# A change to a kernel

A Trainium2 kernel in Tile for eight cores. Each change is traced through the code before it is run; then its result is given, and at the end why.

## The inputs

From the reference program:

~~~python
kernel_name = 'mk_xattn_ffn_d2_seqx_r4_a006cb'
~~~

The reference program's inputs, by name, type and shape, before any split over the cores:

~~~text
x: bfloat16 [4, 512, 512]
ctx_1024: bfloat16 [4, 512, 256]
fside_BxSx2_0: bfloat16 [4, 512, 2]
L0_xattn_Wq: bfloat16 [128, 256]
L0_xattn_bq: bfloat16 [128]
L0_xattn_Wk: bfloat16 [128, 256]
L0_xattn_bk: bfloat16 [128]
L0_ffn_gate_w: bfloat16 [8, 512]
L0_ffn_gate_proj: bfloat16 [8, 352, 512]
L0_ffn_up_proj: bfloat16 [8, 352, 512]
L0_ffn_down_proj: bfloat16 [8, 512, 352]
L1_xattn_Wq: bfloat16 [512, 512]
L1_xattn_Wkv: bfloat16 [256, 1024]
L1_xattn_Wout: bfloat16 [512, 512]
L1_xattn_bout: bfloat16 [512]
L1_ffn_Wg: bfloat16 [1408, 512]
L1_ffn_Wu: bfloat16 [1408, 512]
L1_ffn_Wd: bfloat16 [512, 1408]
L1_ffn_Wr: bfloat16 [8, 512]
L1_ffn_Ag: bfloat16 [8, 16, 512]
L1_ffn_Bg: bfloat16 [8, 1408, 16]
L1_ffn_Au: bfloat16 [8, 16, 512]
L1_ffn_Bu: bfloat16 [8, 1408, 16]
L1_ffn_Ad: bfloat16 [8, 16, 1408]
L1_ffn_Bd: bfloat16 [8, 512, 16]
~~~

## The kernel

This version passes the check below. Parts that the changes do not touch are left out, as marked.

~~~python
import numpy as np
import concourse.bass as bass
from concourse import mybir
BF = mybir.dt.bfloat16
FH = mybir.dt.float16
F32 = mybir.dt.float32
U32 = mybir.dt.uint32
A = mybir.AluOpType
AF = mybir.ActivationFunctionType
X = mybir.AxisListType.X
EPS = 1e-5
CORES = [list(range(8))]
FO = (0, 128, 224)
def input_shard_spec():
    return {
        "x": (("core_a", "core_b"), "hbm", None),
        "ctx_1024": (("core_a", "core_b"), None, None),
        "fside_BxSx2_0": (("core_a", "core_b"), None, None),
    }
def _const_table():
    f = 10000.0 ** (-np.arange(4, dtype=np.float64) / 4)
    fk = np.tile(np.concatenate([f, f]), (128, 1))
    iota8 = np.tile(np.arange(8), (128, 1))
    rows = (np.arange(128) >= 32).astype(np.float32)[:, None]
    return np.concatenate([fk, iota8, rows, np.eye(128)], axis=1).astype(np.float32)
def kernel(tc, ins, outs):
    nc = tc.nc
    V, S, G, T, D = nc.vector, nc.scalar, nc.gpsimd, nc.tensor, nc.sync
    from contextlib import ExitStack
    es = ExitStack()
    with es:
        cst = es.enter_context(tc.sbuf_pool(name="cst", bufs=1))
        wrk = es.enter_context(tc.sbuf_pool(name="wrk", bufs=2))
        ps = es.enter_context(tc.psum_pool(name="ps", bufs=1))
        es0 = ExitStack()
        w0w = es0.enter_context(tc.sbuf_pool(name="w0w", bufs=1))
        def ct(shape, dt, name):
            return cst.tile(shape, dt, name=name)
        PB = {"s": 3, "gu": 2, "acc": 1, "aacc": 1, "av": 1}
        def bank(tag, name, shape=None, dt=F32):
            return ps.tile(shape or [128, 512], dt, name=name, tag=tag, bufs=PB[tag])
        RB = {"pe": 6, "rp": 2, "l12": 2, "l3": 2, "l4": 2}
        def r1k(name, tag, dt=FH, shape=None):
            return wrk.tile(shape or [128, 512], dt, name=name, tag=tag, bufs=RB[tag])
        TB = {"lT12": 4, "lT3": 2, "lT4": 4}
        ET = mybir.EngineType
# ... lines 47 to 60 left out
        S.dma_start(out=bqk[:, 0:1], in_=ins["L0_xattn_bq"].rearrange("(p o) -> p o", o=1))
        S.dma_start(out=bqk[:, 1:2], in_=ins["L0_xattn_bk"].rearrange("(p o) -> p o", o=1))
        S.dma_start(out=xt[0][:], in_=ins["x"][0, 0:128, :])
        S.dma_start(out=xt[1][:], in_=ins["x"][0, 128:256, :])
        S.dma_start(out=tab[:], in_=tab_d[:, :])
        S.dma_start(out=pos[:, 0:4, :], in_=ins["fside_BxSx2_0"][0].rearrange("(j p) c -> p j c", p=128))
        S.activation(out=warm[:], in_=mhalf[:], func=AF.Exp)
# ... lines 68 to 81 left out
        wkv = wrk.tile([128, 2, 1024], BF, name="wkv", tag="wkvo", bufs=1)
# ... lines 83 to 91 left out
        bnat = [
            cst.tile([128, 8, 176], BF, name="bgn"),
            cst.tile([128, 8, 176], BF, name="bun"),
            cst.tile([128, 8, 64], BF, name="bdn"),
        ]
        for c in range(4):
            r = slice(c * 704, (c + 1) * 704)
            q = slice(c * 1024, (c + 1) * 1024)
            gT.append(w0w.tile([128, 4, 704], BF, name=f"gT{c}"))
            uT.append(w0w.tile([128, 4, 704], BF, name=f"uT{c}"))
            d01.append(w0w.tile([128, 2, 1024], BF, name=f"d01_{c}"))
            d2.append(w0w.tile([128, 1, 1024], BF, name=f"d2_{c}"))
# ... lines 104 to 114 left out
        identH = ct([128, 128], FH, "identH")
# ... lines 116 to 122 left out
        def rope_angles():
# ... lines 124 to 130 left out
            MAGIC = 12582912.0
# ... lines 132 to 138 left out
        def rope_tables():
            S.activation(out=warm[:], in_=mhalf[:], func=AF.Silu)
            S.activation(out=sc[:], in_=kk1[:], func=AF.Sin)
            G.tensor_copy(C16[:], sc[:, 0].unsqueeze(3).to_broadcast([128, 6, 8, 2]))
            G.tensor_scalar(out=nS8[:], in0=sc[:, 1], scalar1=-1.0, scalar2=None, op0=A.mult)
        def ln_stats(src, nm):
            st = wrk.tile([128, 6], F32, name="st_" + nm, tag="st_" + nm, bufs=1)
            mv = wrk.tile([128, 2], F32, name="mv_" + nm, tag="mv_" + nm, bufs=1)
            ve = wrk.tile([128, 1], F32, name="ve_" + nm, tag="ve_" + nm, bufs=1)
            rs = wrk.tile([128, 1], F32, name="rs_" + nm, tag="rs_" + nm, bufs=1)
            V.bn_stats(out=st[:], in_=src)
            V.bn_aggr(out=mv[:], in_=st[:])
            V.tensor_scalar_add(ve[:], mv[:, 1:2], EPS)
            G.tensor_tensor(out=rs[:], in0=ve[:], in1=mhalf[:], op=A.pow)
            return mv, rs
        def ln_apply(src, dst, stats):
            mv, rs = stats
            V.tensor_scalar(out=dst, in0=src, scalar1=mv[:, 0:1], scalar2=rs[:], op0=A.subtract, op1=A.mult)
        def layernorm(src, dst, nm):
            ln_apply(src, dst, ln_stats(src, nm))
        def top2(lg, nm):
            t8 = wrk.tile([128, 8], F32, name="t8" + nm, tag="t8" + nm[0])
            ix = wrk.tile([128, 8], U32, name="ix" + nm, tag="ix" + nm[0])
            ixf = wrk.tile([128, 2], F32, name="ixf" + nm, tag="ixf" + nm[0])
            oh = wrk.tile([128, 2, 8], F32, name="oh" + nm, tag="oh" + nm[0])
            V.max(out=t8[:], in_=lg)
            V.max_index(out=ix[:], in_max=t8[:], in_values=lg)
            V.tensor_copy(ixf[:], ix[:, 0:2])
            for s in range(2):
                V.tensor_scalar(out=oh[:, s, :], in0=iota8, scalar1=ixf[:, s : s + 1], scalar2=None, op0=A.is_equal)
            return t8, oh
        def transposed(src, nm, tag, eng, ltag):
            p = bank(tag, "tp" + nm, [128, 4, 128], FH)
            for k in range(4):
                T.transpose(p[:, k, :], src[:, k * 128 : (k + 1) * 128], identH[:])
            dst = wrk.tile([128, 4, 128], FH, name="lT" + nm, tag=ltag, bufs=TB[ltag])
            if eng is S:
                S.copy(dst[:], p[:])
            else:
                V.tensor_copy(dst[:], p[:])
            return dst
        gates = {}
        def gate_act(pg, F, tanh, key):
            g = gates[key] = wrk.tile([128, 2, 128], FH, name="ga", tag="ga", bufs=6)
            S.activation(
                out=g[:, 0:F], in_=pg[:, 0, 0:F], func=AF.Tanh if tanh else AF.Silu, scale=0.5 if tanh else 1.0
            )
        def gate_mul(pg, F, tanh, key):
            g = gates.pop(key)
            if tanh:
                V.scalar_tensor_tensor(
                    out=g[:, 0:F], in0=g[:, 0:F], scalar=1.0, in1=pg[:, 0, 0:F], op0=A.add, op1=A.mult
                )
            return g
        xr = [ct([128, 512], F32, f"xr{t}") for t in range(2)]
        l2T, twB, twZ = [], [], []
        TANH = {(0, 0): False, (0, 1): True, (1, 0): False, (1, 1): False}
        def router0(t):
            p = bank("gu", "rt", [128, 8])
            for k in range(4):
                T.matmul(p[:], lhsT=l2T[t][:, k, :], rhs=rwT[:, k, 0:8], start=k == 0, stop=k == 3)
            yield
            lg = wrk.tile([128, 8], F32, name="lg", tag="lg")
            V.tensor_copy(lg[:], p[:])
            t8, oh = top2(lg[:], f"r{t}")
            c = 0.25 if TANH[0, t] else 0.5
            w2 = wrk.tile([128, 2], F32, name="w2", tag="w2")
            ee = wrk.tile([128, 1], F32, name="ee", tag="ee")
            V.tensor_tensor(out=ee[:], in0=t8[:, 0:1], in1=t8[:, 1:2], op=A.subtract)
            S.activation(out=ee[:], in_=ee[:], func=AF.Tanh, scale=0.5)
            for k, sg in ((0, c), (1, -c)):
                V.tensor_scalar(out=w2[:, k : k + 1], in0=ee[:], scalar1=sg, scalar2=c, op0=A.mult, op1=A.add)
            tw = wrk.tile([128, 8], F32, name="tw", tag="tw")
            twh = wrk.tile([128, 8], FH, name="twh", tag="twh")
            V.tensor_scalar(out=tw[:], in0=oh[:, 0, :], scalar1=w2[:, 0:1], scalar2=None, op0=A.mult)
            V.scalar_tensor_tensor(out=twh[:], in0=oh[:, 1, :], scalar=w2[:, 1:2], in1=tw[:], op0=A.mult, op1=A.add)
            yield
            yield
# ... lines 217 to 219 left out
            for e4 in range(2):
                p = bank("gu", "twb", [128, 4, 128])
                for ei in range(4):
                    e = e4 * 4 + ei
                    T.matmul(
                        p[:, ei, :],
                        lhsT=twh[:, e : e + 1].to_broadcast([128, 128]),
                        rhs=identH[:],
                        start=True,
                        stop=True,
                    )
                S.copy(twB[t][:, e4 * 4 : e4 * 4 + 4, :], p[:])
            V.tensor_scalar(out=twZ[t][:], in0=twB[t][:], scalar1=rowm, scalar2=None, op0=A.mult)
        Kx = ct([128, 8, 512], FH, "Kx")
        Vx = ct([128, 4, 32, 17], BF, "Vx")
        Qz = [ct([128, 8, 4, 128], FH, f"Qz{t}") for t in range(2)]
        krx = [ct([128, 32, 32], FH, f"krx{j}") for j in range(2)]
        qrx = [ct([128, 32, 32], FH, f"qrx{t}") for t in range(2)]
        def rope_steps(p, j, dst):
            ra = r1k("ra", "rp")
            rb = r1k("rb", "rp")
            V.tensor_tensor(
                out=ra[:].rearrange("p (h d) -> p h d", h=32),
                in0=p[:].rearrange("p (h d) -> p h d", h=32),
                in1=C16[:, j].rearrange("p a b -> p (a b)").unsqueeze(1).to_broadcast([128, 32, 16]),
                op=A.mult,
            )
            yield
            pv = p[:].rearrange("p (h d two) -> p h d two", h=32, two=2)
            rv = rb[:].rearrange("p (h d two) -> p h d two", h=32, two=2)
            for o, s in ((0, nS8[:, j]), (1, S8[:, j])):
                V.tensor_tensor(
                    out=rv[:, :, :, o], in0=pv[:, :, :, 1 - o], in1=s.unsqueeze(1).to_broadcast([128, 32, 8]), op=A.mult
                )
            yield
            V.tensor_tensor(
                out=dst[:, :, 0:16],
                in0=ra[:].rearrange("p (h d) -> p h d", h=32),
                in1=rb[:].rearrange("p (h d) -> p h d", h=32),
                op=A.add,
            )
            yield
        LIMIT = 200.0
        kn = ct([128, 4, 32], BF, "kn")
        knm = ct([128, 1], BF, "knm")
        kmax = ct([1, 1], F32, "kmax")
        def norms(src, dst):
            sq = r1k("sq", "rp", BF, [128, 32, 16])
            G.tensor_tensor(out=sq[:], in0=src[:, :, 0:16], in1=src[:, :, 0:16], op=A.mult)
            for w in (8, 4, 2):
                G.tensor_tensor(out=sq[:, :, 0:w], in0=sq[:, :, 0:w], in1=sq[:, :, w : 2 * w], op=A.add)
            G.tensor_tensor(out=dst, in0=sq[:, :, 0], in1=sq[:, :, 1], op=A.add)
        def top_norm(col, out, tag):
            p = bank(tag, "tn", [1, 128])
            T.matmul(p[:], lhsT=col, rhs=identB[:], start=True, stop=True)
            V.tensor_reduce(out=out, in_=p[:], axis=X, op=A.max)
        unsafe = {}
        def check(t, tag):
            qn = wrk.tile([128, 1], BF, name="qn", tag="qn")
            qmax = wrk.tile([1, 1], F32, name="qmax", tag="qmax")
            qs = wrk.tile([128, 32], BF, name="qs", tag="qs")
            norms(qrx[t], qs[:])
            yield
            yield
            yield
            if t == 0:
                V.tensor_reduce(out=knm[:], in_=kn[:].rearrange("p j h -> p (j h)"), axis=X, op=A.max)
                top_norm(knm[:], kmax[:], tag)
            V.tensor_reduce(out=qn[:], in_=qs[:], axis=X, op=A.max)
            top_norm(qn[:], qmax[:], tag)
            flag = unsafe[t] = wrk.tile([1, 1], U32, name="flag", tag="flag")
            V.tensor_scalar(
                out=flag[:], in0=qmax[:], scalar1=kmax[:], scalar2=LIMIT * LIMIT, op0=A.mult, op1=A.is_ge
            )
            yield
        def place_queries(t, tag):
            p = bank(tag, "qxp", [128, 8, 128], FH)
            for g in range(8):
                T.transpose(p[:, g, :], qrx[t][:, 4 * g : 4 * g + 4, :].rearrange("p h u -> p (h u)"), identH[:])
            yield
            yield
            for gh in range(2):
                for i in range(4):
                    r = slice(32 * i, 32 * i + 32)
                    gs = slice(gh * 4, gh * 4 + 4)
                    V.tensor_copy(Qz[t][r, gs, i, :], p[r, gs])
                    if i % 2:
                        yield
        def shift_queries(t, tag):
            f = nc.values_load(unsafe[t][0:1, 0:1], engines=(ET.PE, ET.DVE), min_val=0, max_val=1)
            with tc.If(f > 0):
                for g in range(8):
                    for i in range(4):
                        r = slice(32 * i, 32 * i + 32)
                        p = bank("s", "S")
                        T.matmul(p[:], lhsT=Qz[t][r, g, i, :], rhs=Kx[r, g, :], start=True, stop=True)
                        mx = wrk.tile([128, 1], F32, name="mx", tag="mx", bufs=4)
                        V.tensor_reduce(out=mx[:], in_=p[:], axis=X, op=A.max)
                        V.tensor_scalar(
                            out=qrx[t][:, 4 * g + i, 16:17], in0=mx[:], scalar1=-1.0 / 256, scalar2=None, op0=A.mult
                        )
                for _ in place_queries(t, tag):
                    pass
        def clear_keys():
            G.memset(Vx[:, :, :, 16:17], 1.0)
            for j in range(2):
                G.memset(krx[j][:, :, 17:32], 0.0)
                G.memset(krx[j][:, :, 16:17], 256.0)
        def clear_queries():
            for t in range(2):
                tc.keep_in_program_order(G.memset(qrx[t][:, :, 16:32], 0.0))
                for g in range(8):
                    tc.keep_in_program_order(G.memset(Qz[t][:, g], 0.0))
        def vals(j, tag="av"):
            p = bank(tag, "vv")
            for c in range(2):
                T.matmul(
                    p[:],
                    lhsT=ctxT[:, c, j * 128 : (j + 1) * 128],
                    rhs=wkv[:, c, 512:1024],
                    start=c == 0,
                    stop=c == 1,
                )
            S.copy(Vx[:, j, :, 0:16], p[:].rearrange("p (h d) -> p h d", h=32))
        kps = {}
        def keys_mm(j):
            p = kps[j] = bank("av" if j % 2 else "aacc", "kk")
            for c in range(2):
                T.matmul(
                    p[:],
                    lhsT=ctxT[:, c, j * 128 : (j + 1) * 128],
                    rhs=wkv[:, c, 0:512],
                    start=c == 0,
                    stop=c == 1,
                )
        def keys_t(j):
            p = bank("av" if j % 2 else "aacc", "kxp", [128, 8, 128], FH)
            for g in range(8):
                T.transpose(
                    p[:, g, :], krx[j % 2][:, 4 * g : 4 * g + 4, :].rearrange("p h u -> p (h u)"), identH[:]
                )
            S.copy(Kx[:, :, j * 128 : (j + 1) * 128], p[:])
        bgT = ct([128, 1408], BF, "bgT")
        buT = ct([128, 1408], BF, "buT")
        bdT = ct([128, 512], BF, "bdT")
        def lora_b():
            srts = {}
            def sort(n_):
                src, na = bnat[n_], NA[n_]
                srts[n_] = wrk.tile([128, 11, 128], BF, name="srt", tag="srt", bufs=2)
                tc.keep_in_program_order(
                    G.tensor_copy(
                        srts[n_][:, 0:na, :].rearrange("p a (e r) -> p a e r", e=8),
                        src[:].rearrange("p e (a r) -> p a e r", a=na),
                    )
                )
            NA = (11, 11, 4)
            sort(0)
            sort(1)
            yield
            for n_, dst in enumerate((bgT, buT, bdT)):
                na = NA[n_]
                dv = dst[:].rearrange("p (q a) -> p a q", a=na)
                for a0 in range(0, na, 4):
                    an = min(4, na - a0)
                    p = bank("aacc", "bt", [128, 4, 128], BF)
                    for a in range(an):
                        T.transpose(p[:, a, :], srts[n_][:, a0 + a, :], identB[:])
                    yield
                    S.copy(dv[:, a0 : a0 + an, :], p[:, 0:an, :])
                    yield
                    yield
                if n_ == 0:
                    sort(2)
        GROUPS0, last_mm = [], [None]
        for e in range(0, 8, 2):
            GROUPS0 += [[(e, 0), (e, 1)], [(e + 1, 0), (e + 1, 1)], [(e, 2), (e + 1, 2)]]
        def ffn0(t, tags):
            acc = bank("acc", f"acc0_{t}")
            N = len(GROUPS0)
            pgs, hws = {}, {}
            n = 0
            for k in range(N + 3):
                if k < N:
                    pg = pgs[k] = bank(tags[k % len(tags)], "gu0", [128, 2, 2, 128])
                    for gi, w in ((0, gT), (1, uT)):
                        for fi, (e, c) in enumerate(GROUPS0[k]):
                            f0 = (e % 2) * 352 + FO[c]
                            for d in range(4):
                                T.matmul(
                                    pg[:, gi, fi, :],
                                    lhsT=w[e // 2][:, d, f0 : f0 + 128],
                                    rhs=l2T[t][:, d, :],
                                    start=d == 0,
                                    stop=d == 3,
                                )
                        if gi == 1:
                            gate_act(pg, 2, TANH[0, t], ("f0", t, k))
                        yield
                if 1 <= k <= N:
                    i = k - 1
                    sg = gate_mul(pgs[i], 2, TANH[0, t], ("f0", t, i))
                    e0, c0_ = GROUPS0[i][0]
                    hu = wrk.tile([128, 2, 128], FH, name="hu", tag="hu", bufs=2)
                    twv = (
                        twZ[t][:, e0 : e0 + 2, :]
                        if c0_ == 2
                        else twB[t][:, e0 : e0 + 1, :].to_broadcast([128, 2, 128])
                    )
                    V.tensor_tensor(out=hu[:], in0=pgs[i][:, 1], in1=twv, op=A.mult)
                    hws[i] = wrk.tile([128, 2, 128], BF, name="hw", tag="hw", bufs=4)
                    V.tensor_tensor(out=hws[i][:], in0=sg[:], in1=hu[:], op=A.mult)
                if k >= 3:
                    i = k - 3
                    for fi, (e, c) in enumerate(GROUPS0[i]):
                        q, o = e // 2, (e % 2) * 512
                        w = d01[q][:, c, o : o + 512] if c < 2 else d2[q][:, 0, o : o + 512]
                        T.matmul(acc[:], lhsT=hws[i][:, fi, :], rhs=w, start=n == 0, stop=n == 23)
                        n += 1
                yield
            V.tensor_tensor(out=xr[t][:], in0=acc[:], in1=xr[t][:], op=A.add)
        ans = {}
        def att_prep(t, prep):
            l3 = r1k(f"l3_{t}", "l3")
            st = ln_stats(xr[t][:], f"c{t}")
            for _ in range(5):
                yield
            ln_apply(xr[t][:], l3[:], st)
            yield
            G.tensor_tensor(out=xr[t][:], in0=xr[t][:], in1=boutb[:], op=A.add)
            yield
            p = bank(prep, f"tpc{t}", [128, 4, 128], FH)
            for k in range(4):
                T.transpose(p[:, k, :], l3[:, k * 128 : (k + 1) * 128], identH[:])
            yield
            l3T = wrk.tile([128, 4, 128], FH, name=f"lTc{t}", tag="lT3", bufs=2)
            V.tensor_copy(l3T[:], p[:])
            yield
            p = bank(prep, "qq")
            for d in range(4):
                T.matmul(p[:], lhsT=l3T[:, d, :], rhs=wqn[:, d, :], start=d == 0, stop=d == 3)
            yield
            yield
            yield
            yield from rope_steps(p, 4 + t, qrx[t])
            yield from place_queries(t, prep)
            yield from check(t, prep)
        def att_units(t):
            an = ans[t] = r1k(f"an{t}", "l3")
            anv = an[:].rearrange("p (h d) -> p h d", h=32)
            pes, avs = {}, {}
            def values(u):
                g, j = u // 4, u % 4
                if u % 16 == 0:
                    avs[g // 4] = bank("av", f"av{t}", [128, 16, 17])
                av, pe = avs[g // 4], pes.pop(u)
                for i in range(4):
                    h = 4 * g + i
                    T.matmul(
                        av[:, h % 16, :],
                        lhsT=pe[:, i * 128 : (i + 1) * 128],
                        rhs=Vx[:, j, h, :],
                        start=(h % 16 == 0 and j == 0),
                        stop=j == 3,
                        skip_group_check=True,
                    )
                if u % 16 == 15:
                    gh = u // 16
                    rd = wrk.tile([128, 16], F32, name="rd", tag="rd")
                    V.reciprocal(out=rd[:], in_=av[:, :, 16])
                    V.tensor_tensor(
                        out=anv[:, gh * 16 : gh * 16 + 16, :],
                        in0=av[:, :, 0:16],
                        in1=rd[:].unsqueeze(2).to_broadcast([128, 16, 16]),
                        op=A.mult,
                    )
            for u in range(32):
                g, j = u // 4, u % 4
                p = bank("s", "S")
                T.matmul(
                    p[:],
                    lhsT=Kx[:, g, j * 128 : (j + 1) * 128],
                    rhs=Qz[t][:, g].rearrange("p i q -> p (i q)"),
                    start=True,
                    stop=True,
                )
                pes[u] = r1k("pe", "pe", BF)
                S.activation(out=pes[u][:], in_=p[:], func=AF.Exp, scale=0.25)
                if u >= 2:
                    values(u - 2)
                yield
            values(30)
            values(31)
        def att_end(t):
            an = ans[t]
            yield
            p = bank("av", f"tpn{t}", [128, 4, 128], FH)
            for k in range(4):
                T.transpose(p[:, k, :], an[:, k * 128 : (k + 1) * 128], identH[:])
            yield
            anT = wrk.tile([128, 4, 128], FH, name=f"lTn{t}", tag="lT3", bufs=2)
            V.tensor_copy(anT[:], p[:])
            yield
            p = bank("av", "po")
            for d in range(4):
                T.matmul(p[:], lhsT=anT[:, d, :], rhs=wout[:, d, :], start=d == 0, stop=d == 3)
            yield
            yield
            V.tensor_tensor(out=xr[t][:], in0=p[:], in1=xr[t][:], op=A.add)
            yield
        GROUPS1 = [(0, 1), (2, 3), (4, 5), (6, 7), (8, 9), (10,)]
        l4Ts, mTs, xas = {}, {}, {}
        def ffn1_prep(t, prep):
            l4 = r1k(f"l4_{t}", "l4")
            st = ln_stats(xr[t][:], f"d{t}")
            for _ in range(5):
                yield
            ln_apply(xr[t][:], l4[:], st)
            yield
            p = bank(prep, f"tpd{t}", [128, 4, 128], FH)
            for k in range(4):
                T.transpose(p[:, k, :], l4[:, k * 128 : (k + 1) * 128], identH[:])
            yield
            l4T = l4Ts[t] = wrk.tile([128, 4, 128], FH, name=f"lTd{t}", tag="lT4", bufs=4)
            V.tensor_copy(l4T[:], p[:])
            yield
        def ffn1_route(t, prep):
            l4T = l4Ts[t]
            p = bank(prep, "rt1", [128, 8])
            for k in range(4):
                T.matmul(p[:], lhsT=l4T[:, k, :], rhs=rwT[:, k, 8:16], start=k == 0, stop=k == 3)
            yield
            lg = wrk.tile([128, 8], F32, name="lg1", tag="lg1")
            V.tensor_copy(lg[:], p[:])
            nm = wrk.tile([128, 1], F32, name="nm", tag="nm")
            ex = wrk.tile([128, 8], F32, name="ex", tag="ex")
            sx = wrk.tile([128, 1], F32, name="sx", tag="sx")
            pr = wrk.tile([128, 2], F32, name="pr", tag="pr")
            mk = wrk.tile([128, 4, 8], FH, name="mk", tag="mk")
            t8, oh = top2(lg[:], f"s{t}")
            V.tensor_scalar_mul(nm[:], t8[:, 0:1], -1.0 if TANH[1, t] else -0.5)
            V.tensor_copy(mk[:, 0, :], oh[:, 0, :])
            V.tensor_tensor(out=mk[:, 1, :], in0=oh[:, 1, :], in1=oh[:, 0, :], op=A.subtract)
            yield
            yield
            yield
            mx16 = r1k("mx16", "l4", shape=[128, 4, 8, 16])
            V.tensor_copy(mx16[:, 0:2], mk[:, 0:2].unsqueeze(3).to_broadcast([128, 2, 8, 16]))
            yield
            yield
            p = bank(prep, "mkp", [128, 4, 128], FH)
            for s in range(2):
                T.transpose(p[:, s, :], mx16[:, s].rearrange("p e r -> p (e r)"), identH[:])
            yield
            mT = mTs[t] = wrk.tile([128, 4, 128], FH, name="mT", tag="lT4", bufs=4)
            V.tensor_copy(mT[:, 0:2], p[:, 0:2])
            xa = xas[t] = wrk.tile([128, 2, 2, 128], FH, name="xa", tag="xa")
            px = bank(prep, "xap", [128, 2, 128]) if prep != "aacc" else bank("acc", "xap", [128, 2, 128])
            for gi, w in ((0, agT), (1, auT)):
                for d in range(4):
                    T.matmul(px[:, gi, :], lhsT=w[:, d, :], rhs=l4T[:, d, :], start=d == 0, stop=d == 3)
            yield
            for s in range(2):
                V.scalar_tensor_tensor(
# ... lines 584 to 586 left out
                    in1=mT[:, s : s + 1, :].to_broadcast([128, 2, 128]),
                    op0=A.mult,
                    op1=A.mult,
                )
            yield
            if TANH[1, t]:
                S.activation(out=ex[:], in_=t8[:], func=AF.Exp, bias=nm[:], scale=1.0, accum_out=sx[:])
                yield
                yield
            else:
                S.activation(out=ex[:], in_=t8[:], func=AF.Tanh, bias=nm[:], scale=0.5)
                yield
                yield
                e2 = wrk.tile([128, 8], F32, name="e2", tag="e2")
                V.tensor_scalar(out=e2[:], in0=ex[:], scalar1=-1.0, scalar2=1.0, op0=A.mult, op1=A.add)
                V.reciprocal(out=e2[:], in_=e2[:])
                V.scalar_tensor_tensor(out=ex[:], in0=ex[:], scalar=1.0, in1=e2[:], op0=A.add, op1=A.mult)
                V.tensor_reduce(out=sx[:], in_=ex[:], axis=X, op=A.add)
            V.reciprocal(out=sx[:], in_=sx[:])
# ... lines 606 to 621 left out
        def ffn1(t, tags, ob, acct, aacct, lag, ntanh):
            l4T = l4Ts[t]
            N = len(GROUPS1)
            gus, hbs, hss = {}, {}, {}
            accs = []
            def open_acc():
                accs.append(bank(acct, f"acc1_{t}"))
                accs.append(bank(aacct, f"aacc{t}", [128, 2, 128]))
            def base(g):
# ... lines 631 to 645 left out
                hbs[g] = wrk.tile([128, 2, 128], BF, name="hb", tag="hb", bufs=6)
                hss[g] = wrk.tile([128, 2, 2, 128], BF, name="hs", tag="hs", bufs=6)
# ... lines 648 to 661 left out
            def mul(g, k):
                F = len(GROUPS1[g])
                a = gate_mul(gus[g], F, g < ntanh, ("f1", t, g, k))
                dst = hbs[g][:, 0:F] if k == 0 else hss[g][:, 0:F, k - 1, :]
                V.scalar_tensor_tensor(
                    out=dst,
                    in0=a[:, 0:F],
                    scalar=2.0 if ntanh and g >= ntanh else 1.0,
                    in1=gus[g][:, 1, 0:F],
                    op0=A.mult,
                    op1=A.mult,
                )
            def down(g):
                if not accs:
                    open_acc()
                for fi, f in enumerate(GROUPS1[g]):
                    T.matmul(
# ... lines 679 to 681 left out
                        start=f == 0,
                        stop=False,
                        skip_group_check=True,
                    )
# ... lines 686 to 694 left out
            if lag == 1:
                for g in range(N + 2):
# ... lines 697 to 712 left out
                    yield
            else:
                for g in range(N + 5):
                    if ok(g):
# ... lines 717 to 731 left out
                    yield
            acc, aacc = accs
            dm = wrk.tile([128, 2, 128], BF, name="dm", tag="dm")
            V.tensor_tensor(out=dm[:], in0=aacc[:], in1=mTs[t][:, 2:4, :], op=A.mult)
            yield
            for s in range(2):
                T.matmul(acc[:], lhsT=dm[:, s, :], rhs=bdT[:], start=False, stop=s == 1, skip_group_check=True)
            yield
            V.scalar_tensor_tensor(
                out=ob, in0=acc[:], scalar=0.5 if ntanh else 1.0, in1=xr[t][:], op0=A.mult, op1=A.add
            )
        def run(*gens, until=None, steps=10**6):
            live = [[g, n, 0] for g, n in gens]
            for _ in range(steps):
                if not live:
                    return
                k = min(live, key=lambda v: (v[2] + 1) / v[1])
                try:
                    next(k[0])
                    k[2] += 1
                except StopIteration:
                    live.remove(k)
                    if k[0] is until:
                        return
        def chain(*gs):
            for g in gs:
                yield from g
        WgT = WuT = agT = auT = WdT = adT = every = wout = None
        def late_out():
            nonlocal wout
            wout = wrk.tile([128, 4, 512], BF, name="wout", tag="wkvo", bufs=1)
            D.dma_start(out=wout[:], in_=ins["L1_xattn_Wout"].rearrange("(k p) n -> p k n", p=128))
        def late_weights():
            nonlocal WgT, WuT, agT, auT, WdT, adT, every
            es0.close()
            late = es.enter_context(tc.sbuf_pool(name="late", bufs=1, reuse_waits="tile"))
            WgT = late.tile([128, 4, 1408], BF, name="WgT")
            WuT = late.tile([128, 4, 1408], BF, name="WuT")
            agT = late.tile([128, 4, 128], BF, name="agT")
            auT = late.tile([128, 4, 128], BF, name="auT")
            WdT = late.tile([128, 11, 512], BF, name="WdT")
            adT = late.tile([128, 11, 128], BF, name="adT")
            every = [late.tile([128, 8, 512], BF, name=f"every{t}") for t in range(2)]
            D.dma_start(out=agT[:], in_=ins["L1_ffn_Ag"].rearrange("e r d -> (e r) d"), transpose=True)
            D.dma_start(out=auT[:], in_=ins["L1_ffn_Au"].rearrange("e r d -> (e r) d"), transpose=True)
            D.dma_start(out=WgT[:], in_=ins["L1_ffn_Wg"][:, :], transpose=True)
            D.dma_start(out=WuT[:], in_=ins["L1_ffn_Wu"][:, :], transpose=True)
            D.dma_start(out=WdT[:], in_=ins["L1_ffn_Wd"][:, :], transpose=True)
            D.dma_start(out=adT[:], in_=ins["L1_ffn_Ad"].rearrange("e r d -> (e r) d"), transpose=True)
        def gather(t, ob):
            with tc.collective(replica_groups=CORES, shared_outs=[every[t][:]], sems=1) as cc:
                (recv,) = cc.sems
                cc.remote_dma_broadcast_einops(every[t][:], ob, remote_sem=recv, repeat="R p f -> S p R f")
                cc.wait_inc(recv, 16, acquire=[every[t][:]])
            with tc.If(nc.sync.partition_id() == 0):
                D.dma_start(
                    out=outs[0].rearrange("b (h t p) d -> t p (b h) d", h=2, t=2)[t], in_=every[t][:]
                )
# ... lines 790 to 796 left out
        with tc.manual_schedule(engines={ET.PE, ET.Activation, ET.DVE}):
            clear_keys()
            V.tensor_copy(bqkf[:], bqk[:])
            sa = [ln_stats(xt[0][:], "a0")]
            l1 = [r1k(f"l1_{t}", "l12") for t in range(2)]
            for w, b, dst in ((wq0, 0, qT), (wk0, 1, kT)):
                p = bank("gu", "qk")
                for c in range(2):
                    T.matmul(p[:], lhsT=w[:, c, :], rhs=ctxT[:, c, :], start=c == 0, stop=c == 1)
                if b == 0:
                    V.tensor_scalar(out=dst[:], in0=p[:], scalar1=bqkf[:, 0:1], scalar2=None, op0=A.add)
                else:
                    S.activation(out=dst[:], in_=p[:], func=AF.Identity, bias=bqkf[:, 1:2], scale=1.0)
            V.tensor_copy(identH[:], identF)
            ln_apply(xt[0][:], l1[0][:], sa[0])
            V.tensor_copy(identB[:], identF)
            P0, dg, sums, mxs = [], [], [], []
            def energy(i):
                p = bank("s", "en")
                T.matmul(p[:], lhsT=qT[:, i * 128 : (i + 1) * 128], rhs=kT[:], start=True, stop=True)
                mx = wrk.tile([128, 1], F32, name="mx", tag="mx", bufs=4)
                V.tensor_reduce(out=mx[:], in_=p[:], axis=X, op=A.max, negate=True)
                P0.append(r1k(f"P0_{i}", "pe"))
                sums.append(wrk.tile([128, 1], F32, name="ss", tag="ss", bufs=4))
                S.activation(out=P0[i][:], in_=p[:], func=AF.Exp, bias=mx[:], scale=1.0, accum_out=sums[i][:])
            def diag(i):
                V.reciprocal(out=sums[i][:], in_=sums[i][:])
                dg.append(ct([128, 128], FH, f"dg{i}"))
                V.tensor_scalar(out=dg[i][:], in0=identH[:], scalar1=sums[i][:], scalar2=None, op0=A.mult)
            energy(0)
            energy(1)
            l1T.append(transposed(l1[0], "a0", "gu", S, "lT12"))
            energy(2)
            keys_mm(0)
            diag(0)
            sa.append(ln_stats(xt[1][:], "a1"))
            energy(3)
            vals(0)
            p = bank("gu", "rwp", [128, 4, 16], BF)
            for k in range(4):
                T.transpose(p[:, k, :], rw[:, k * 128 : (k + 1) * 128], identB[0:16, 0:16])
            diag(1)
            diag(2)
            ln_apply(xt[1][:], l1[1][:], sa[1])
            diag(3)
            V.tensor_copy(rwT[:], p[:])
            l1T.append(transposed(l1[1], "a1", "gu", S, "lT12"))
            for j in range(4):
                p = bank("s", "at")
                for i in range(4):
                    T.matmul(
# ... lines 848 to 853 left out
                if j == 0:
                    S.copy(attT[:, j, :], p[:])
                    rope_angles()
                elif j == 2:
                    S.copy(attT[:, j, :], p[:])
                else:
                    V.tensor_copy(attT[:, j, :], p[:])
            rope_tables()
            xm = []
            for t in range(2):
                xm.append(bank("acc" if t == 0 else "gu", "xm"))
                for j in range(4):
                    T.matmul(xm[t][:], lhsT=l1T[t][:, j, :], rhs=attT[:, j, :], start=j == 0, stop=j == 3)
            vals(1)
            vals(2, "s")
            vals(3, "s")
            l2 = [r1k(f"l2_{t}", "l12") for t in range(2)]
            V.tensor_tensor(out=xr[0][:], in0=xm[0][:], in1=xt[0][:], op=A.add)
            sb0 = ln_stats(xr[0][:], "b0")
            V.tensor_tensor(out=xr[1][:], in0=xm[1][:], in1=xt[1][:], op=A.add)
            ln_apply(xr[0][:], l2[0][:], sb0)
            keys_mm(1)
            l2T.append(transposed(l2[0], "b0", "gu", S, "lT12"))
            r0, f00 = router0(0), ffn0(0, ["s"])
            next(r0)
            next(f00)
            next(f00)
            sb1 = ln_stats(xr[1][:], "b1")
            clear_queries()
            next(r0)
            next(f00)
            next(f00)
            next(f00)
            ln_apply(xr[1][:], l2[1][:], sb1)
            for _ in r0:
                pass
            def l0_rest():
                l2T.append(transposed(l2[1], "b1", "gu", S, "lT12"))
                yield
                yield from rope_steps(kps[0], 0, krx[0])
                norms(krx[0], kn[:, 0])
                yield
                yield
                keys_t(0)
                yield
                yield
                yield from router0(1)
                keys_mm(2)
                for j in range(1, 4):
                    yield
                    yield from rope_steps(kps[j], j, krx[j % 2])
                    norms(krx[j % 2], kn[:, j])
                    yield
                    yield
                    keys_t(j)
                    yield
                    yield
                    if j == 1:
                        keys_mm(3)
            rest = l0_rest()
            run((f00, 33), (rest, 36), steps=69)
            for _ in rest:
                pass
            late_out()
            f01 = ffn0(1, ["gu", "gu", "s", "gu", "gu", "s"] + ["gu"] * 6)
            run((f00, 3), (f01, 6), until=f00)
            S.activation(out=warm[:], in_=mhalf[:], func=AF.Exp)
            p0, lb = att_prep(0, "av"), lora_b()
            run((p0, 23), (f01, 20), (lb, 1), until=p0)
            next(f01)
            next(f01)
            shift_queries(0, "av")
            u0 = att_units(0)
            run((u0, 12), (f01, 14), (lb, 14), until=f01)
            p1 = att_prep(1, "gu")
            run((u0, 20), (p1, 22), (lb, 20), until=u0)
            late_weights()
            u1 = att_units(1)
            e0 = chain(att_end(0), ffn1_prep(0, "aacc"))
            run((p1, 3), (e0, 5), until=p1)
            for _ in lb:
                pass
            shift_queries(1, "gu")
            run((u1, 14), (e0, 15), until=e0)
            r0 = ffn1_route(0, "aacc")
            f10 = ffn1(0, ["gu", "gu", "s", "s", "s"], ob[0][:], "acc", "aacc", 2, 2)
            run((u1, 18), (r0, 16), (f10, 6), until=u1)
            for _ in r0:
                pass
            e1 = chain(att_end(1), ffn1_prep(1, "av"))
            run((e1, 17), (f10, 12), until=e1)
            f11 = ffn1(1, ["gu", "s", "s", "s", "gu", "gu"], ob[1][:], "acc", "aacc", 2, 0)
            r1 = ffn1_route(1, "av")
            run((r1, 20), (f10, 14), until=f10)
            gather(0, ob[0][:])
            run((r1, 10), (f11, 9), until=r1)
            for _ in f11:
                pass
        gather(1, ob[1][:])
~~~

## The check

Each version is built for the chip and then run in the instruction-level simulator with its race detector on. The run must end, and the outputs must be finite and agree with the reference within bounds. A version can fail by a data race, a semaphore race, a deadlock, NaN or inf, wrong values, a read of memory that it has not written, or a refusal by the build. The simulator fills memory that was never written with NaN and refuses most reads of bytes that still belong to an earlier tile. Tile gives a tile its slot at its first write; tiles of one tag take their slots in the order in which the code first writes them, while other ready work may be reordered; a deadlock over slots is found when the kernel is built. The race detector takes semaphore waits and drains, with what follows from them, as order. Queue order serves between TensorE's matmuls and transposes, except in the row-tile case below; on another engine it does not order a compute instruction's write after an earlier compute instruction's read, whatever the distance. It also counts as data races, when nothing orders them, two engines on one PSUM bank and 32-partition quadrant, reads included; two matmuls from different row tiles of one tiling mode into one bank and quadrant; and two Pool instructions in which different Q7 cores both read or both write the same 16 partitions, the cores being counted from each operand's start partition. A wait on an engine's compute instruction covers its earlier compute instructions. Most reads of SBUF or PSUM bytes last written under another tensor's name are refused, padding included.

## Change 1, to the kernel above

~~~diff
--- before.py
+++ after.py
@@ -263,9 +263,12 @@
         kn = ct([128, 4, 32], BF, "kn")
         knm = ct([128, 1], BF, "knm")
         kmax = ct([1, 1], F32, "kmax")
-        def norms(src, dst):
-            sq = r1k("sq", "rp", BF, [128, 32, 16])
-            G.tensor_tensor(out=sq[:], in0=src[:, :, 0:16], in1=src[:, :, 0:16], op=A.mult)
+        def norms(src, dst, square=True):
+            if square:
+                sq = r1k("sq", "rp", BF, [128, 32, 16])
+                G.tensor_tensor(out=sq[:], in0=src[:, :, 0:16], in1=src[:, :, 0:16], op=A.mult)
+            else:
+                sq = src
             for w in (8, 4, 2):
                 G.tensor_tensor(out=sq[:, :, 0:w], in0=sq[:, :, 0:w], in1=sq[:, :, w : 2 * w], op=A.add)
             G.tensor_tensor(out=dst, in0=sq[:, :, 0], in1=sq[:, :, 1], op=A.add)
@@ -274,37 +277,37 @@
             T.matmul(p[:], lhsT=col, rhs=identB[:], start=True, stop=True)
             V.tensor_reduce(out=out, in_=p[:], axis=X, op=A.max)
         unsafe = {}
-        def check(t, tag):
+        def check_keys(tag):
+            V.tensor_reduce(out=knm[:], in_=kn[:].rearrange("p j h -> p (j h)"), axis=X, op=A.max)
+            yield
+            top_norm(knm[:], kmax[:], tag)
+        def check(t, qs, tag):
             qn = wrk.tile([128, 1], BF, name="qn", tag="qn")
             qmax = wrk.tile([1, 1], F32, name="qmax", tag="qmax")
-            qs = wrk.tile([128, 32], BF, name="qs", tag="qs")
-            norms(qrx[t], qs[:])
-            yield
-            yield
-            yield
-            if t == 0:
-                V.tensor_reduce(out=knm[:], in_=kn[:].rearrange("p j h -> p (j h)"), axis=X, op=A.max)
-                top_norm(knm[:], kmax[:], tag)
             V.tensor_reduce(out=qn[:], in_=qs[:], axis=X, op=A.max)
             top_norm(qn[:], qmax[:], tag)
             flag = unsafe[t] = wrk.tile([1, 1], U32, name="flag", tag="flag")
             V.tensor_scalar(
                 out=flag[:], in0=qmax[:], scalar1=kmax[:], scalar2=LIMIT * LIMIT, op0=A.mult, op1=A.is_ge
             )
-            yield
-        def place_queries(t, tag):
-            p = bank(tag, "qxp", [128, 8, 128], FH)
+        def place_queries(t, tag, split=False):
+            ps_ = [bank(tag, "qxp", [128, 4, 128], FH) for _ in range(2)]
             for g in range(8):
-                T.transpose(p[:, g, :], qrx[t][:, 4 * g : 4 * g + 4, :].rearrange("p h u -> p (h u)"), identH[:])
-            yield
+                T.transpose(
+                    ps_[g // 4][:, g % 4, :], qrx[t][:, 4 * g : 4 * g + 4, :].rearrange("p h u -> p (h u)"), identH[:]
+                )
             yield
             for gh in range(2):
                 for i in range(4):
                     r = slice(32 * i, 32 * i + 32)
                     gs = slice(gh * 4, gh * 4 + 4)
-                    V.tensor_copy(Qz[t][r, gs, i, :], p[r, gs])
-                    if i % 2:
+                    if split and gh:
+                        S.copy(Qz[t][r, gs, i, :], ps_[gh][r])
+                    else:
+                        V.tensor_copy(Qz[t][r, gs, i, :], ps_[gh][r])
+                    if not split and i % 2:
                         yield
+            yield
         def shift_queries(t, tag):
             f = nc.values_load(unsafe[t][0:1, 0:1], engines=(ET.PE, ET.DVE), min_val=0, max_val=1)
             with tc.If(f > 0):
@@ -386,7 +389,7 @@
                     for a in range(an):
                         T.transpose(p[:, a, :], srts[n_][:, a0 + a, :], identB[:])
                     yield
-                    S.copy(dv[:, a0 : a0 + an, :], p[:, 0:an, :])
+                    V.tensor_copy(dv[:, a0 : a0 + an, :], p[:, 0:an, :])
                     yield
                     yield
                 if n_ == 0:
@@ -442,12 +445,15 @@
         def att_prep(t, prep):
             l3 = r1k(f"l3_{t}", "l3")
             st = ln_stats(xr[t][:], f"c{t}")
-            for _ in range(5):
+            if t == 0:
+                yield from check_keys("av")
+                yield
+                yield
+            for _ in range(2 if t == 0 else 5):
                 yield
             ln_apply(xr[t][:], l3[:], st)
             yield
             G.tensor_tensor(out=xr[t][:], in0=xr[t][:], in1=boutb[:], op=A.add)
-            yield
             p = bank(prep, f"tpc{t}", [128, 4, 128], FH)
             for k in range(4):
                 T.transpose(p[:, k, :], l3[:, k * 128 : (k + 1) * 128], identH[:])
@@ -460,19 +466,36 @@
                 T.matmul(p[:], lhsT=l3T[:, d, :], rhs=wqn[:, d, :], start=d == 0, stop=d == 3)
             yield
             yield
-            yield
-            yield from rope_steps(p, 4 + t, qrx[t])
-            yield from place_queries(t, prep)
-            yield from check(t, prep)
-        def att_units(t):
-            an = ans[t] = r1k(f"an{t}", "l3")
-            anv = an[:].rearrange("p (h d) -> p h d", h=32)
+            rope = rope_steps(p, 4 + t, qrx[t])
+            next(rope)
+            yield
+            next(rope)
+            qs = wrk.tile([128, 32], BF, name="qs", tag="qs")
+            if t == 0:
+                sq = r1k("sq", "pe", BF, [128, 32, 16])
+                S.activation(out=sq[:], in_=p[:].rearrange("p (h d) -> p h d", h=32), func=AF.Square)
+                norms(sq, qs[:], square=False)
+            yield
+            for _ in rope:
+                yield
+            if t == 1:
+                norms(qrx[t], qs[:])
+            yield from place_queries(t, prep, split=t == 0)
+            yield
+            check(t, qs, prep)
+            yield
+        done = [0]
+        def att_units():
             pes, avs = {}, {}
-            def values(u):
+            def values(n):
+                t, u = n // 32, n % 32
                 g, j = u // 4, u % 4
+                if u == 0:
+                    ans[t] = r1k(f"an{t}", "l3")
+                anv = ans[t][:].rearrange("p (h d) -> p h d", h=32)
                 if u % 16 == 0:
                     avs[g // 4] = bank("av", f"av{t}", [128, 16, 17])
-                av, pe = avs[g // 4], pes.pop(u)
+                av, pe = avs[g // 4], pes.pop(n)
                 for i in range(4):
                     h = 4 * g + i
                     T.matmul(
@@ -493,7 +516,8 @@
                         in1=rd[:].unsqueeze(2).to_broadcast([128, 16, 16]),
                         op=A.mult,
                     )
-            for u in range(32):
+            for n in range(64):
+                t, u = n // 32, n % 32
                 g, j = u // 4, u % 4
                 p = bank("s", "S")
                 T.matmul(
@@ -503,24 +527,25 @@
                     start=True,
                     stop=True,
                 )
-                pes[u] = r1k("pe", "pe", BF)
-                S.activation(out=pes[u][:], in_=p[:], func=AF.Exp, scale=0.25)
-                if u >= 2:
-                    values(u - 2)
-                yield
-            values(30)
-            values(31)
-        def att_end(t):
+                pes[n] = r1k("pe", "pe", BF)
+                S.activation(out=pes[n][:], in_=p[:], func=AF.Exp, scale=0.25)
+                if n >= 2:
+                    values(n - 2)
+                done[0] = n + 1
+                yield
+            values(62)
+            values(63)
+        def att_end(t, tag):
             an = ans[t]
             yield
-            p = bank("av", f"tpn{t}", [128, 4, 128], FH)
+            p = bank(tag, f"tpn{t}", [128, 4, 128], FH)
             for k in range(4):
                 T.transpose(p[:, k, :], an[:, k * 128 : (k + 1) * 128], identH[:])
             yield
             anT = wrk.tile([128, 4, 128], FH, name=f"lTn{t}", tag="lT3", bufs=2)
             V.tensor_copy(anT[:], p[:])
             yield
-            p = bank("av", "po")
+            p = bank(tag, "po")
             for d in range(4):
                 T.matmul(p[:], lhsT=anT[:, d, :], rhs=wout[:, d, :], start=d == 0, stop=d == 3)
             yield
@@ -740,10 +765,10 @@
             V.scalar_tensor_tensor(
                 out=ob, in0=acc[:], scalar=0.5 if ntanh else 1.0, in1=xr[t][:], op0=A.mult, op1=A.add
             )
-        def run(*gens, until=None, steps=10**6):
+        def run(*gens, until=None, steps=10**6, unit=10**6):
             live = [[g, n, 0] for g, n in gens]
             for _ in range(steps):
-                if not live:
+                if not live or done[0] >= unit:
                     return
                 k = min(live, key=lambda v: (v[2] + 1) / v[1])
                 try:
@@ -835,6 +860,7 @@
             p = bank("gu", "rwp", [128, 4, 16], BF)
             for k in range(4):
                 T.transpose(p[:, k, :], rw[:, k * 128 : (k + 1) * 128], identB[0:16, 0:16])
+            vals(1, "acc")
             diag(1)
             diag(2)
             ln_apply(xt[1][:], l1[1][:], sa[1])
@@ -864,7 +890,6 @@
                 xm.append(bank("acc" if t == 0 else "gu", "xm"))
                 for j in range(4):
                     T.matmul(xm[t][:], lhsT=l1T[t][:, j, :], rhs=attT[:, j, :], start=j == 0, stop=j == 3)
-            vals(1)
             vals(2, "s")
             vals(3, "s")
             l2 = [r1k(f"l2_{t}", "l12") for t in range(2)]
@@ -915,32 +940,30 @@
             for _ in rest:
                 pass
             late_out()
-            f01 = ffn0(1, ["gu", "gu", "s", "gu", "gu", "s"] + ["gu"] * 6)
+            f01 = ffn0(1, ["gu", "gu", "s"] + ["gu"] * 9)
             run((f00, 3), (f01, 6), until=f00)
             S.activation(out=warm[:], in_=mhalf[:], func=AF.Exp)
-            p0, lb = att_prep(0, "av"), lora_b()
-            run((p0, 23), (f01, 20), (lb, 1), until=p0)
-            next(f01)
-            next(f01)
-            shift_queries(0, "av")
-            u0 = att_units(0)
-            run((u0, 12), (f01, 14), (lb, 14), until=f01)
+            p0, lb = att_prep(0, "s"), lora_b()
+            run((p0, 21), (f01, 16), (lb, 1), until=p0)
+            shift_queries(0, "gu")
+            ua = att_units()
+            run((ua, 12), (f01, 15), (lb, 8), until=f01)
+            late_weights()
             p1 = att_prep(1, "gu")
-            run((u0, 20), (p1, 22), (lb, 20), until=u0)
-            late_weights()
-            u1 = att_units(1)
-            e0 = chain(att_end(0), ffn1_prep(0, "aacc"))
-            run((p1, 3), (e0, 5), until=p1)
+            run((ua, 17), (p1, 26), (lb, 12), until=p1)
+            run((ua, 2), (lb, 1), steps=3)
+            shift_queries(1, "gu")
+            run((ua, 2), (lb, 2), unit=34)
             for _ in lb:
                 pass
-            shift_queries(1, "gu")
-            run((u1, 14), (e0, 15), until=e0)
+            e0 = chain(att_end(0, "gu"), ffn1_prep(0, "aacc"))
+            run((ua, 14), (e0, 15), until=e0)
             r0 = ffn1_route(0, "aacc")
             f10 = ffn1(0, ["gu", "gu", "s", "s", "s"], ob[0][:], "acc", "aacc", 2, 2)
-            run((u1, 18), (r0, 16), (f10, 6), until=u1)
+            run((ua, 16), (r0, 16), (f10, 6), until=ua)
             for _ in r0:
                 pass
-            e1 = chain(att_end(1), ffn1_prep(1, "av"))
+            e1 = chain(att_end(1, "av"), ffn1_prep(1, "av"))
             run((e1, 17), (f10, 12), until=e1)
             f11 = ffn1(1, ["gu", "s", "s", "s", "gu", "gu"], ob[1][:], "acc", "aacc", 2, 0)
             r1 = ffn1_route(1, "av")
~~~

### Trace

**1. The hunks, in order.**
- `norms`: gains `square`; with False it folds `src` itself in place on Pool.
- `check_keys`/`check`: key norm split off; `check` becomes a plain function taking `qs`.
- `place_queries`: one bank [128,8,128] FH becomes two tiles [128,4,128] FH of the same tag; optional ScalarE copies.
- `lora_b`: evacuation of `bt` (tag `aacc`) moves from ScalarE to VectorE.
- `att_prep`: key check on `av`, Square into a `pe` tile, fewer yields.
- `att_units`: one generator of 64 units, `done` counter; `ans[t]` created at u == 0.
- `att_end(t, tag)`: bank tag is a parameter.
- `run`: `unit` limit.
- `vals(1, "acc")` moved earlier.
- Main sequence: f01 tags become `["gu","gu","s"] + ["gu"]*9`; p0 on `s`; `shift_queries(0, "gu")`; `late_weights` earlier; new weights.

**2. `norms(sq, qs, square=False)`.** Is the source legal for Pool? `sq` is SBUF, written by `S.activation(... func=AF.Square)` from PSUM `p`. Pool touches no PSUM. The slice `0:w` with w = 8, 4, 2 and then columns 0 and 1 covers 16 elements, all written. Rope is a rotation of pairs, so the norm without it is the same up to rounding. The `pe` tag has 6 slots; the P0 tiles are finished by then. This closes.

**3. `check_keys("av")`.** Are `kn[:, 0..3]` all written? `for _ in rest: pass` ends before p0 starts, and l0_rest calls `norms` for j = 0 and for 1 to 3. `kmax` is written before `check(0)`. The `av` bank is free, since its tiles from `vals` and the keys have been read by then and the attention units have not begun. Closed.

**4. ScalarE copies in `place_queries`.** With split, gh = 0 goes to VectorE from `ps_[0]`, gh = 1 to ScalarE from `ps_[1]`. Do the two engines meet in one bank? Two live PSUM tiles are each padded to a bank, so they do not. The outputs are SBUF, partitions 32i to 32i+31 on both sides. Legal.

**5. Slots of `s` during p0.** `PB["s"]` is 3. The `qq` tile's last reader is the second rope step and the Square, both before the transposes. The two `qxp` tiles then need two slots. f01's only `s` tile is k = 2, read in the third part of k = 3. Enough slots here.

**6. Where f01 stands when p0 ends.** `ffn0` has N = 12 and yields three times for each k < 12: after gi = 0, after gi = 1, and after the products of k − 1 and the down matmuls. Total 36 + 3 = 39 yields. f00 takes 2 + 3 calls by hand, then 33 of the 69 steps: 38. In `run((f00, 3), (f01, 6), until=f00)` the picks are f01, f00, f01, f01, f00 (stops). So f01 has 3 calls, k = 0 complete. (router0 is partly left out; a small change of this count is weighed in step 8.)

Now p0's yields for t = 0: 1 in `check_keys`, 2, 2 (five); after `ln_apply` 6; after the transposes 7; after the l3T copy 8; after the q matmul 9, 10; rope 11, 12, 13; `place_queries` 14, 15; then 16; after `check` 17. The 18th call stops it. At weight 21 that call has key 18/21 = 0.857. f01 at weight 16 is taken while (c+1)/16 < 0.857: 13/16 = 0.8125 is taken, 14/16 = 0.875 is not. `lb` at 1/1 is never taken. So f01 gets 13 more, 16 in all.

Calls 1 to 15 finish k = 0..4; call 16 is k = 5, gi = 0. `pgs[4]` has been written and gated, but its readers `gate_mul(pgs[4])` and `in0=pgs[i][:, 1]` are in call 18. `pgs[5]` has its gi = 0 half written. Tags: k = 4 is `gu`, k = 5 is `gu`. `PB["gu"]` is 2, so both `gu` slots are held.

**7. `shift_queries(0, "gu")` at that point.** The two `next(f01)` before it are gone, and the tag was `av`, which held nothing. Does the body need a `gu` slot? Inside `with tc.If(f > 0)`, `place_queries(t, tag)` builds `ps_` as two `gu` tiles. The eight transposes write both, g = 0..3 the first and g = 4..7 the second, before any copy. So two `gu` slots must be free at once.

Who frees them? The slot of `pgs[4]` is free only after the VectorE instructions of call 18, that of `pgs[5]` after call 21. Those calls come in the later `run((ua, 12), (f01, 15), (lb, 8), until=f01)`. Could they be moved ahead? PE, Activation and DVE lie under `tc.manual_schedule(engines={ET.PE, ET.Activation, ET.DVE})`, so their order is the written one, and an If is scheduled as one unit. VectorE's part of the If holds the `V.tensor_copy(Qz...)` that read `ps_`, and these precede call 18. The PE transposes wait for `pgs[4]`'s release; the release waits for VectorE instructions behind the If; VectorE's If body waits for the transposes. `pgs[5]` moreover lacks its gi = 1 matmuls on PE, which stand behind the If too. This is a cycle. That the branch is seldom taken at run time does not help, because slots are assigned when the kernel is built.

**8. Does it hang on the exact count?** At each end of a k from 3 to 11 one `gu` tile is still unread, leaving at most one slot for two tiles. Only k = 2 is `s`. A shift of a call or two around call 16 changes nothing.

**9. `shift_queries(1, "gu")`.** f01 has finished by `until=f01`, p1 by `until=p1`; `lb` uses `aacc`. Both `gu` slots can come free. Closed.

**10. `att_units`.** Unit n = 33 emits `values(31)` and sets `done[0] = 34`, so `run(..., unit=34)` ends with `ans[0]` fully written before `att_end(0, "gu")`. The `av` tile for n = 32 follows the division of the earlier one. Closed.

**11. `late_weights` earlier and `vals(1, "acc")`.** `es0.close()` follows f01's last read of gT, uT, d01 and d2. `acc` is first needed later by `xm`, after the S.copy of `vv`. Both close.

**12. Weighing.** One fault stands: in the first `shift_queries`, two `gu` tiles are wanted while f01 holds both slots with readers behind the If. It needs no special timing and is met at the build. The forecast is a deadlock over PSUM slots.

Verdict before the run: it deadlocks (chance of passing: 5 in 100).

### Result

The version deadlocked.

~~~text
concourse.bass_interp.DeadlockException: Deadlock detected!
Tile srt_1611 (needed by I-1612, InstTensorCopy from kernel.py::374) is waiting for a slot of tag 'srt' (without tag= or offset=, a tile's tag is its name) of pool 'wrk' (bufs=2); all of that tag's slots are held by srt_1309, srt_1311.
Tile qxp_1277 (needed by I-1116, BassTileConditionalBlock from kernel.py::313) is waiting for a slot of tag 'gu' of pool 'ps' (bufs=2); all of that tag's slots are held by gu0_1044, gu0_1096.
If the tiles on a line above must be live at the same time, raise bufs= for their tag or give some of them another tag.
Core 0, ins I-1295, InstMatmult from kernel.py::412 deadlocked waiting for instruction I-1116, BassTileConditionalBlock from kernel.py::313 to start in instruction I-1295
Core 0, ins I-1296, InstMatmult from kernel.py::412 deadlocked waiting for instruction I-1295, InstMatmult from kernel.py::412 to start in instruction I-1296
Core 0, ins I-1297, InstMatmult from kernel.py::412 deadlocked waiting for instruction I-1296, InstMatmult from kernel.py::412 to start in instruction I-1297
Core 0, ins I-1302, InstMatmult from kernel.py::412 deadlocked waiting for instruction I-1301, InstMatmult from /op
~~~

## Trying a fix

Step 7 found this: block I-1116 wants qxp_1277 while gu0_1044 and gu0_1096, pgs[4] and pgs[5], hold `gu`. I-1295 stands behind the block, and srt_1611 likely follows from that. The message is cut. The two `qxp` tiles need two slots at once; `s` has three.

~~~diff
--- before.py
+++ after.py
@@ -946,5 +946,5 @@
             p0, lb = att_prep(0, "s"), lora_b()
             run((p0, 21), (f01, 16), (lb, 1), until=p0)
-            shift_queries(0, "gu")
+            shift_queries(0, "s")
             ua = att_units()
             run((ua, 12), (f01, 15), (lb, 8), until=f01)
~~~

The `s` tiles of p0 and f01's k = 2 have all their readers before the If, and each S tile inside it is reduced before place_queries takes two of three slots. The tile waits also order the row tiles. The sort then follows its transposes. The second shift stays on `gu`, free by then. The remaining risk is a hidden fault in the reordered schedule, for example units 32 to 34 reading Qz[1] before the second shift, which matters only when that branch is taken. Chance of passing: 79 in 100.

The patched version passed the check.

The run confirms that `s` has the slots that the first shift needs; the branch's values are not shown to be tested, and the patched version was not run on a chip. The patch cures the fault for the check and gives up only the `gu` tag there. By count, ua has emitted 35 units before `shift_queries(1, "gu")`; that shift belongs before unit 32. When the branch is taken, units 32 to 34 read `Qz[1]` without the shift and unit 35 reads it with the shift, although all four add into the same heads. That order still needs mending.

## Why change 1 failed

A slot comes free only after the last use of its tile, and engines under `tc.manual_schedule` keep the written order. So a block must not need a slot whose release waits for instructions written after the block on engines that the block holds. The rule comes from the code and the message; the run of the patched version agrees with it.

Before the change, `shift_queries(0, "av")` took one `qxp` tile from a bank that f01 never uses.

On a chip. The build stops while the instructions are being ordered, so no program exists and nothing reaches a chip.

The trace in hindsight. Step 7 decided it, using the count of step 6, and both hold. Step 6 rested partly on left-out lines of `router0`; step 8 covered this by noting that after any k from 3 to 11 at most one `gu` slot is free for two tiles. The patched version keeps `shift_queries(1, "gu")`, the `unit=34` limit and the earlier `late_weights()`, and its pass agrees with the closures of steps 9, 10 and 11. Step 10 is right that `ans[0]` is written in time, but `run(..., unit=34)` is not what secures it: `done[0]` is already 35 there, so that run returns without emitting anything. The trace did not foresee the wait on `srt`, nor weigh that units of the second tile are emitted before the second shift.

To carry over. When a change moves a block between steps of an interleaved generator, or makes it take two tiles where it took one, count the slots of that tag still held at that point whose readers are written after the block. Include tiles taken inside an If that is rarely entered, because their slots are assigned at build time.
